# A change to a kernel

A Trainium2 kernel in Tile for eight cores. Each change is traced through the code before it is run; then its result is given, and at the end why.

## The inputs

From the reference program:

~~~python
kernel_name = 'mk_seq_postln_d1_jaxref_r8_39c0b5'
~~~

The reference program's inputs, by name, type and shape, before any split over the cores:

~~~text
L0_attn_x: bfloat16 [1, 2048, 128]
L0_attn_W_dq: bfloat16 [64, 128]
L0_attn_W_uq: bfloat16 [128, 64]
L0_attn_W_dkv: bfloat16 [64, 128]
L0_attn_W_uk: bfloat16 [128, 64]
L0_attn_W_uv: bfloat16 [128, 64]
L0_attn_W_o: bfloat16 [128, 128]
L0_ffn_w_router: bfloat16 [128, 8]
L0_ffn_wi: bfloat16 [8, 128, 512]
L0_ffn_wo: bfloat16 [8, 512, 128]
~~~

## The kernel

This version passes the check below. Lines that stand in the diff are not repeated here, as marked.

~~~python
from concourse import mybir
import concourse.bass as bass
F32 = mybir.dt.float32
BF = mybir.dt.bfloat16
F16 = mybir.dt.float16
I32 = mybir.dt.int32
U32 = mybir.dt.uint32
ALU = mybir.AluOpType
AF = mybir.ActivationFunctionType
AX = mybir.AxisListType
ET = mybir.EngineType
RG = [list(range(8))]
SCALE = 8.0 ** -0.5
EPS = 1e-5
CAP = 80.0
HEAD = 155.0
TOP = 212.0
def input_shard_spec():
    return {"L0_attn_W_o": (("core_a", "core_b", "hbm"), None)}
def exchange(tc, o, i, **k):
    with tc.collective(replica_groups=RG, shared_outs=[o], sems=1) as cc:
        (r,) = cc.sems
        inc = cc.remote_dma_broadcast_einops(o, i, remote_sem=r, **k)
        cc.wait_inc(r, inc, acquire=[o])
def kernel(tc, ins, outs):
    nc = tc.nc
    with tc.sbuf_pool(name="const", bufs=1) as cp, tc.sbuf_pool(name="work", bufs=1) as wp, \
            tc.psum_pool(name="ps", bufs=1) as ps:
        with tc.manual_schedule(engines={ET.PE, ET.Activation, ET.DVE}):
            body(tc, nc, ins, outs[0], cp, wp, ps)
def body(tc, nc, ins, out, cp, wp, ps):
    x = ins["L0_attn_x"]
    V_, A_, T_, G_ = nc.vector, nc.scalar, nc.tensor, nc.gpsimd
    def sb(shape, dt, name):
        return cp.tile(shape, dt, name=name)
    def tmp(shape, dt, name, bufs=2):
        return wp.tile(shape, dt, name=name, tag=name, bufs=bufs)
    def stile():
        return ps.tile([128, 2, 512], F32, name="s", tag="s", bufs=3)
# ... lines 40 to 69 stand in the diff
    iopf = sb([128, 1], F32, "iopf")
    V_.tensor_copy(iopf[:], iop[:])
    idf = sb([128, 128], F32, "idf")
    V_.tensor_scalar(idf[:], ioc[:], iopf[:, 0:1], None, ALU.is_equal)
    idb = sb([128, 128], BF, "idb")
    V_.tensor_copy(idb[:], idf[:])
    PH = sb([128, 4, 32], F16, "PH")
# ... lines 77 to 265 stand in the diff
    Wp = sb([128, 8, 128], BF, "Wp")
    onesb = sb([128, 128], BF, "onesb")
# ... lines 268 to 273 stand in the diff
    nc.sync.dma_start(out=xo[:], in_=x[0, :, :].rearrange("(T p r) c -> p T r c", T=2, r=8)[:, :, bass.ds(pid_s, 1), :])
    nc.sync.dma_start(out=wr[:], in_=ins["L0_ffn_w_router"][:, :])
    for hh in range(2):
        nc.sync.dma_start(out=wi[:, 4 * hh:4 * hh + 4, :],
# ... lines 278 to 339 stand in the diff
                       [[(4 * G + 2, 256, 256, 0), (4 * G + 3, 384, 128, 256)]]]
    def scores(G, unit, last):
        ts = [stile() for _ in unit]
        for t, tile_ in zip(ts, unit):
            for (j, off, wdt, col) in tile_:
                for h in range(2):
                    r = 32 * (2 * (j % 2) * (len(tile_) == 1) + h)
                    T_.matmul(t[:, h, col:col + wdt], KA[r:r + 32, 128 * j:128 * j + 128],
                              QA[r:r + 32, 512 * G + off:512 * G + off + wdt], start=True, stop=True)
                if j == 0 and G == 0:
                    for h in range(2):
                        T_.matmul(t[:, h, 0:128], idb[:], negT[:], start=False, stop=True, skip_group_check=True)
        Ps = []
        for t, tile_ in zip(ts, unit):
            wtot = sum(c[2] for c in tile_)
            P = tmp([128, 2, 512], F32, "P", 8)
            A_.activation(P[:, :, 0:wtot], t[:, :, 0:wtot], AF.Exp, scale=SCALE)
            for (j, off, wdt, col) in tile_:
                if j >= 4 * G and j > 0:
                    eng = V_ if last else G_
                    eng.tensor_tensor(P[:, :, col:col + 128], P[:, :, col:col + 128],
                                      mT[:].unsqueeze(1).to_broadcast([128, 2, 128]), ALU.mult)
            Ps.append(P)
        return Ps
    def pv(G, unit, Ps):
        for P, tile_ in zip(Ps, unit):
# ... lines 366 to 376 stand in the diff
        else:
            V_.tensor_copy(ysb[:], yt[:])
        if G == 1:
            V_.memset(yt[64:128, 0:128], 0.0)
        st["ysb"] = ysb
    def finish_b(G):
        b = G % 2
        ysb = st["ysb"]
        m = mtile()
        mv = m[:, 0:144].rearrange("p (s c) -> p s c", s=8)
        yv = ysb[:].rearrange("p (t s) -> p s t", s=8)
        for a in range(2):
            for S in range(8):
                p0 = 64 * b + 32 * a
                T_.matmul(mv[p0:p0 + 32, S, :], yv[:, S, 32 * a:32 * a + 32], sel[:], start=True, stop=True)
        rng = slice(64 * b, 64 * b + 64)
        mvh = mv[rng].rearrange("p s (h c) -> p s h c", h=2)
        rec = tmp([128, 8, 2], F32, "rec")
        V_.reciprocal(rec[rng], mvh[:, :, :, 8])
        yn = tmp([128, 8, 16], F32, "yn")
# ... lines 397 to 403 stand in the diff
        V_.bn_aggr(mv[:], s6[:])
        lnv = tmp([128, 1], F32, name + "l")
# ... lines 406 to 456 stand in the diff
        for k in range(8):
            T_.matmul(pos[:, 0:16], Wp[:, k, :], MA[:, 7 - k, :], start=k == 0, stop=False)
        for k in range(8):
            T_.matmul(pos[:, 8:16], onesb[:], MA[:, k, 0:8], start=False, stop=k == 7)
        cb2 = tmp([128, 16], F32, "cb2")
        V_.scalar_tensor_tensor(cb2[:], pos[:, 0:16], CAP, gm[:].rearrange("p k e -> p (k e)"), ALU.is_lt, ALU.mult)
        cb = tmp([128, 8], F32, "cb")
        V_.tensor_add(cb[:], cb2[:, 0:8], cb2[:, 8:16])
        mo[T]["cb"] = cb
# ... lines 466 to 472 stand in the diff
            V_.tensor_relu(hT[:], hp)
        mo[T]["h%d" % e] = hT
    def ffn_out(T, e, o):
        hT = mo[T]["h%d" % e]
        for f in range(4):
            T_.matmul(o, hT[:, 128 * f:128 * f + 128], wo[:, e, f, :], start=f == 0, stop=f == 3)
    def combine(T, e, o):
        if e == 0:
            mo[T]["acc"] = tmp([128, 128], F32, "acc")
# ... lines 482 to 493 stand in the diff
        if e % 2 == 0:
            ffn_in(0, e, st["fo"][:, 0, :], False)
        else:
            m = mtile()
            ffn_in(0, e, m[:], False)
    def ffn0_out(e):
# ... lines 500 to 558 stand in the diff
~~~

## The check

Each version is built for the chip and then run in the instruction-level simulator with its race detector on. The run must end, and the outputs must be finite and agree with the reference within bounds. A version can fail by a data race, a semaphore race, a deadlock, NaN or inf, wrong values, a read of memory that it has not written, or a refusal by the build. The simulator fills memory that was never written with NaN and refuses most reads of bytes that still belong to an earlier tile. Tile gives a tile its slot at its first write; tiles of one tag take their slots in the order in which the code first writes them, while other ready work may be reordered; a deadlock over slots is found when the kernel is built.

## Change 1, to the kernel above

~~~diff
--- before.py
+++ after.py
@@ -40,30 +40,27 @@
     def mtile():
         return ps.tile([128, 512], F32, name="m", tag="m", bufs=1)
     iop = sb([128, 1], I32, "iop")
-    G_.iota(iop[:], [[0, 1]], base=0, channel_multiplier=1)
     ioc = sb([128, 128], F32, "ioc")
-    G_.iota(ioc[:], [[1, 128]], base=0, channel_multiplier=0, allow_small_or_imprecise_dtypes=True)
     wuq = sb([128, 64], BF, "wuq")
     wuk = sb([128, 64], BF, "wuk")
     wuv = sb([128, 64], BF, "wuv")
     wdq = sb([64, 128], BF, "wdq")
     wdkv = sb([64, 128], BF, "wdkv")
     wo_s = sb([16, 128], BF, "wo_s")
-    xt = sb([128, 16, 128], BF, "xt")
-    def load_x(eng, g):
-        eng.dma_start(out=xt[:, 4 * g:4 * g + 4, :],
-                      in_=x[0, 512 * g:512 * g + 512, :].rearrange("(p j) c -> p j c", j=4))
+    xt = sb([128, 2, 8, 128], BF, "xt")
+    warm = sb([128, 512], BF, "warm")
+    A_.preload_act_table_set("natural_log_exp_and_others")
     nc.sync.dma_start(out=wuq[:], in_=ins["L0_attn_W_uq"][:, :])
-    A_.dma_start(out=wuk[:], in_=ins["L0_attn_W_uk"][:, :])
+    nc.sync.dma_start(out=wuk[:], in_=ins["L0_attn_W_uk"][:, :])
     nc.sync.dma_start(out=wdq[:], in_=ins["L0_attn_W_dq"][:, :])
-    A_.dma_start(out=wo_s[:], in_=ins["L0_attn_W_o"][:, :])
     nc.sync.dma_start(out=wdkv[:], in_=ins["L0_attn_W_dkv"][:, :])
-    A_.dma_start(out=wuv[:], in_=ins["L0_attn_W_uv"][:, :])
-    load_x(nc.sync, 0)
-    load_x(A_, 1)
-    A_.preload_act_table_set("natural_log_exp_and_others")
-    load_x(nc.sync, 2)
-    load_x(nc.sync, 3)
+    for hf in range(2):
+        nc.sync.dma_start(out=xt[:, hf], in_=x[0, 1024 * hf:1024 * hf + 1024, :].rearrange("(p j) c -> p j c", j=8))
+    V_.memset(warm[:], 0.5)
+    G_.iota(iop[:], [[0, 1]], base=0, channel_multiplier=1)
+    G_.iota(ioc[:], [[1, 128]], base=0, channel_multiplier=0, allow_small_or_imprecise_dtypes=True)
+    G_.dma_start(out=wo_s[:], in_=ins["L0_attn_W_o"][:, :])
+    G_.dma_start(out=wuv[:], in_=ins["L0_attn_W_uv"][:, :])
     pid_v = V_.partition_id()
     pid_g = G_.partition_id()
     pid_s = nc.sync.partition_id()
@@ -77,189 +74,186 @@
     PL = sb([128, 4, 32], F16, "PL")
     G_.memset(PH[:], 0.0)
     G_.memset(PL[:], 0.0)
-    hkm = sb([128, 2, 128], F16, "hkm")
-    G_.memset(hkm[:], 0.0)
-    CP = sb([128, 4, 4, 128], F16, "CP")
-    G_.memset(CP[:], 0.0)
     wdqs = sb([64, 16], F32, "wdqs")
     G_.tensor_copy(wdqs[:], wdq[:, bass.ds(pid_g * 16, 16)])
     wdkv32 = sb([64, 128], F32, "wdkv32")
     G_.tensor_copy(wdkv32[:], wdkv[:])
-    idh = sb([128, 128], F16, "idh")
-    V_.tensor_copy(idh[:], idf[:])
+    CP = sb([128, 4, 4, 128], F16, "CP")
+    G_.memset(CP[:, 1], 0.0)
+    V = sb([128, 16, 2, 9], F32, "V")
+    G_.memset(V[:], 1.0)
     qmi = sb([128, 1], I32, "qmi")
     V_.tensor_single_scalar(qmi[:], iop[:], 31, ALU.bitwise_and)
     qm = sb([128, 1], F32, "qm")
     V_.tensor_copy(qm[:], qmi[:])
     row0 = sb([128, 1], F32, "row0")
-    V_.tensor_single_scalar(row0[:], qm[:], 0.0, ALU.is_equal)
     t0 = sb([128, 1], F32, "t0")
     t1 = sb([128, 1], F32, "t1")
     mnk = sb([128, 1], F32, "mnk")
     mnq = sb([128, 1], F32, "mnq")
-    V_.tensor_single_scalar(t0[:], qm[:], 9.0, ALU.is_ge)
-    V_.tensor_single_scalar(t1[:], qm[:], 17.0, ALU.is_ge)
-    V_.tensor_sub(mnk[:], t1[:], t0[:])
-    V_.tensor_add(mnk[:], mnk[:], row0[:])
-    V_.tensor_single_scalar(mnq[:], t1[:], -1.0, ALU.mult)
+    idh = sb([128, 128], F16, "idh")
+    WSC = ps.tile([128, 512], F32, name="yt", tag="yt", bufs=1)
+    def keep_warm(n, cols=512, dst=None):
+        for _ in range(n):
+            T_.matmul((WSC if dst is None else dst)[:, 0:cols], warm[:, 0:128], warm[:, 0:cols], start=True, stop=True)
+    keep_warm(4)
     m = mtile()
     T_.matmul(m[0:64, 0:128], wuq[:], idb[:], start=True, stop=True)
     T_.matmul(m[0:64, 128:192], wuq[:], wuk[:], start=True, stop=True)
-    T_.matmul(m[:, 192:208], wo_s[:], idb[0:16, 0:16], start=True, stop=True)
+    keep_warm(1, 256)
     U = sb([64, 64], F32, "U")
     V_.tensor_copy(U[:], m[0:64, 128:192])
-    woT = sb([128, 16], BF, "woT")
-    A_.activation(woT[:], m[:, 192:208], AF.Copy)
     uqs = sb([64, 16], BF, "uqs")
     V_.tensor_copy(uqs[:], m[0:64, bass.ds(pid_v * 16, 16)])
-    m = mtile()
-    T_.matmul(m[0:64, 0:16], U[:], wdqs[:], start=True, stop=True)
-    T_.matmul(m[0:64, 16:32], wuv[:], woT[:], start=True, stop=True)
-    kv = sb([64, 32], F32, "kv")
-    V_.tensor_copy(kv[:], m[0:64, 0:32])
-    xT = sb([128, 2048], BF, "xT")
-    def transpose_x(g, s, bank):
-        sv = s[:, bank, :].rearrange("c (p j) -> c j p", j=4)
-        for j in range(4):
-            T_.matmul(sv[:, j, :], xt[:, 4 * g + j, :], idb[:], start=True, stop=True)
     w = mtile()
+    T_.matmul(w[0:64, 64:80], U[:], wdqs[:], start=True, stop=True)
     T_.matmul(w[:, 0:16], wdq[:], uqs[:], start=True, stop=True)
-    T_.matmul(w[:, 16:48], wdkv32[:], kv[:], start=True, stop=True)
+    keep_warm(1, 256)
+    kv = sb([64, 16], F32, "kv")
+    V_.tensor_copy(kv[:], w[0:64, 64:80])
+    T_.matmul(w[:, 16:32], wdkv32[:], kv[:], start=True, stop=True)
+    keep_warm(2)
     w4 = w[:, 0:32].rearrange("p (g d) -> p g d", g=4).unsqueeze(2).to_broadcast([128, 4, 3, 8])
     PH4 = PH[:, :, 1:25].rearrange("p g (a d) -> p g a d", a=3)
     PL4 = PL[:, :, 1:25].rearrange("p g (a d) -> p g a d", a=3)
     V_.tensor_copy(PH4, w4)
-    WNh = sb([128, 48], F16, "WNh")
-    A_.activation(WNh[:], w[:, 0:48], AF.Copy)
     V_.tensor_tensor(PL4, w4, PH4, ALU.subtract)
-    WNl = sb([128, 48], F16, "WNl")
-    V_.tensor_tensor(WNl[:], w[:, 0:48], WNh[:], ALU.subtract)
-    sx = stile()
-    transpose_x(0, sx, 0)
-    transpose_x(1, sx, 1)
-    A_.activation(xT[:, 0:512], sx[:, 0, :], AF.Copy)
-    V_.tensor_copy(xT[:, 512:1024], sx[:, 1, :])
+    V_.tensor_single_scalar(row0[:], qm[:], 0.0, ALU.is_equal)
+    xT = sb([128, 2048], BF, "xT")
+    def transpose_x(g, dst):
+        hf, lo = g // 2, 64 * (g % 2)
+        sv = dst.rearrange("c (p j) -> c j p", j=8)
+        for j in range(8):
+            T_.matmul(sv[:, j, :], xt[lo:lo + 64, hf, j, :], idb[lo:lo + 64, lo:lo + 64], start=True, stop=True)
     QA = sb([128, 2048], F16, "QA")
     KA = sb([128, 2048], F16, "KA")
-    V = sb([128, 16, 2, 9], F32, "V")
-    G_.memset(V[:], 1.0)
-    yt = ps.tile([128, 512], F32, name="yt", tag="yt", bufs=1)
-    V_.memset(yt[:], 0.0)
     WT = {0: PH, 1: PL}
-    def project(s, bank, qk, G):
+    def project(dst, qk, G):
         cols = slice(512 * G, 512 * G + 512)
         for n in range(2):
             for par in range(2):
-                T_.matmul(s[64 * par:64 * par + 64, bank, :],
+                T_.matmul(dst[64 * par:64 * par + 64, :],
                           WT[n][:, 2 * qk:2 * qk + 2, :].rearrange("p h c -> p (h c)"), xT[:, cols],
                           start=n == 0, stop=n == 1)
-    def norms(pr, kx_prev):
-        m = mtile()
-        mv = m[:, 0:384].rearrange("p (b c) -> p b c", b=8)
-        for b in range(8):
-            blk = 8 * pr + b
-            for n, W_ in enumerate((WNh, WNl)):
-                T_.matmul(mv[:, b, :], xT[:, 128 * blk:128 * blk + 128], W_[:], start=n == 0, stop=n == 1)
-        V_.tensor_copy(V[:, 8 * pr:8 * pr + 8, :, 0:8], mv[:, :, 32:48].rearrange("p b (h d) -> p b h d", h=2))
-        qk = tmp([128, 8, 32], F32, "qk")
-        V_.tensor_copy(qk[:], mv[:, :, 0:32])
+    kxs = []
+    def norm_a(blocks, nv):
+        nb = len(blocks)
+        for n_, blk in enumerate(blocks):
+            T_.matmul(nv[:, 32 * n_:32 * n_ + 32], xT[:, 128 * blk:128 * blk + 128], PH[:, :, 1:9],
+                      start=True, stop=True)
         sq = tmp([128, 8, 32], F32, "sq")
-        G_.tensor_tensor(sq[:], qk[:], qk[:], ALU.mult)
-        n2 = tmp([128, 8, 4], F32, "n2")
-        V_.reduce_sum(n2[:], sq[:].rearrange("p b (g d) -> p b g d", g=4), axis=AX.X)
+        return sq, nb
+    def norm_b(sq, nb):
+        n2 = tmp([128, 4, nb], F32, f"n2{nb}")
+        V_.reduce_sum(n2[:].rearrange("p g b -> p b g"), sq[:, 0:nb].rearrange("p b (g d) -> p b g d", g=4), axis=AX.X)
         return n2
-    def norms2(n2, kx_prev):
-        m = mtile()
-        nk = tmp([128, 8, 2], F32, "nk")
-        V_.tensor_copy(nk[:], n2[:, :, 2:4])
-        T_.matmul(m[0:16, 0:128], nk[:].rearrange("p b h -> p (b h)"), idf[:], start=True, stop=True)
+    def norm_c(n2, nb, nv):
+        T_.matmul(nv[0:2 * nb, 256:384], n2[:, 2:4, :].rearrange("p h b -> p (h b)"), idf[:], start=True, stop=True)
         km = tmp([16, 1], F32, "km")
-        V_.reduce_max(km[:], m[0:16, 0:128], axis=AX.X)
-        return km, n2
-    def norms3(km, n2, kx_prev):
-        m = mtile()
-        kmb = tmp([16, 128], F32, "kmb")
-        V_.tensor_copy(kmb[:], km[:, 0:1].to_broadcast([16, 128]))
-        T_.matmul(m[:, 0:16], kmb[:], idf[0:16, 0:16], start=True, stop=True)
-        kx = sb([128, 2], F32, f"kx{0 if kx_prev is None else 1}")
-        V_.reduce_max(kx[:], m[:, 0:16].rearrange("p (b h) -> p h b", h=2), axis=AX.X)
-        if kx_prev is not None:
-            V_.tensor_tensor(kx[:], kx[:], kx_prev[:], ALU.max)
+        V_.reduce_max(km[0:2 * nb], nv[0:2 * nb, 256:384], axis=AX.X)
+        return km
+    def norm_d(km, nb, nv):
+        T_.matmul(nv[:, 384:384 + 2 * nb], km[0:2 * nb, 0:1].to_broadcast([2 * nb, 128]), idf[0:2 * nb, 0:2 * nb],
+                  start=True, stop=True)
+        kx = sb([128, 2], F32, f"kx{len(kxs)}")
+        V_.reduce_max(kx[:], nv[:, 384:384 + 2 * nb].rearrange("p (h b) -> p h b", h=2), axis=AX.X)
+        if kxs:
+            V_.tensor_tensor(kx[:], kx[:], kxs[-1][:], ALU.max)
+        kxs.append(kx)
+    def norm_e(n2, nb):
+        eng = G_
         b2 = tmp([128, 8, 2], F32, "b2")
-        V_.tensor_tensor(b2[:], n2[:, :, 0:2], kx[:].unsqueeze(1).to_broadcast([128, 8, 2]), ALU.mult)
+        eng.tensor_tensor(b2[:, 0:nb], n2[:, 0:2, :].rearrange("p h b -> p b h"), kxs[-1][:].unsqueeze(1).to_broadcast([128, nb, 2]), ALU.mult)
+        b9 = tmp([128, 8, 2], F32, "b9")
+        eng.tensor_single_scalar(b9[:, 0:nb], b2[:, 0:nb], 9.05, ALU.mult)
         bi = tmp([128, 8, 2], I32, "bi")
-        V_.tensor_single_scalar(bi[:], b2[:].bitcast(I32), 1, ALU.logical_shift_right)
+        V_.tensor_single_scalar(bi[:, 0:nb], b9[:, 0:nb].bitcast(I32), 1, ALU.logical_shift_right)
         bs = tmp([128, 8, 2], I32, "bs")
-        V_.tensor_single_scalar(bs[:], bi[:], 0x1FC00000, ALU.add)
-        return kx, bs
+        V_.tensor_single_scalar(bs[:, 0:nb], bi[:, 0:nb], 0x1FC00000, ALU.add)
+        return bs
     def sample(G, hq, dst):
-        for i in range(4):
-            if G == 0 and i == 0:
-                continue
-            T_.matmul(dst[:, 128 * i:128 * i + 128], hq[:, 128 * i:128 * i + 128],
-                      hkm[:, :, 0:64], start=True, stop=True)
+        for i in range(1 if G == 0 else 0, 4):
+            for h in range(2):
+                T_.matmul(dst[:, 128 * i + 64 * h:128 * i + 64 * h + 64], hq[32 * h:32 * h + 32, 128 * i:128 * i + 128],
+                          hk0[32 * h:32 * h + 32, 0:64], start=True, stop=True)
     def sample0(hq, dst):
-        T_.matmul(dst[:, 0:256], hq[:, 0:128], hkm[:].rearrange("p h k -> p (h k)"), start=True, stop=True)
         for h in range(2):
+            T_.matmul(dst[:, 128 * h:128 * h + 128], hq[32 * h:32 * h + 32, 0:128], hk0[32 * h:32 * h + 32, 0:128],
+                      start=True, stop=True)
             T_.matmul(dst[:, 128 * h:128 * h + 128], idb[:], negm[:], start=False, stop=True, skip_group_check=True)
-    def refpoint(G, dst, bs, dst0=None):
-        cm = tmp([128, 4, 2], F32, "cm")
-        i0 = 0 if dst0 is None else 1
+    def ref_max(cm, dst, i0):
         V_.reduce_max(cm[:, i0:4].rearrange("p i h -> p (i h)"),
                       dst[:, 128 * i0:512].rearrange("p (i h k) -> p (i h) k", i=4 - i0, h=2), axis=AX.X)
-        if dst0 is not None:
-            V_.reduce_max(cm[:, 0, :], dst0[:, 0:256].rearrange("p (h k) -> p h k", h=2), axis=AX.X)
+    def ref_place(G, cm, bs, b0):
+        i0 = 1 if G == 0 else 0
         cr = tmp([128, 4, 2], F32, "cr")
-        b0 = 4 * (G % 2)
-        V_.scalar_tensor_tensor(cr[:, i0:4], bs[:].bitcast(F32)[:, b0 + i0:b0 + 4, :], -(TOP + HEAD), cm[:, i0:4],
+        V_.scalar_tensor_tensor(cr[:, i0:4], bs[:].bitcast(F32)[:, b0 + i0:b0 + 4, :], -3 * (TOP + HEAD), cm[:, i0:4],
                                 ALU.add, ALU.max)
-        if dst0 is not None:
+        if i0:
             V_.tensor_copy(cr[:, 0, :], cm[:, 0, :])
         V_.tensor_scalar(CP[:, G].rearrange("p i (a h z) -> p i a h z", a=2, h=2)[:, :, :, :, 0],
-                         cr[:].unsqueeze(2).to_broadcast([128, 4, 2, 2]), -1.0, -HEAD, ALU.mult, ALU.add)
-    def place_ref(G, sq_, bank):
+                         cr[:].unsqueeze(2).to_broadcast([128, 4, 2, 2]), -1.0 / 3, -HEAD, ALU.mult, ALU.add)
+    def place_ref(G, dst):
         for i in range(4):
-            T_.matmul(sq_[:, bank, 128 * i:128 * i + 128], CP[:, G, i, :], idh[:], start=False, stop=True,
+            T_.matmul(dst[:, 128 * i:128 * i + 128], CP[:, G, i, :], idh[:], start=False, stop=True,
                       skip_group_check=True)
     def low(dst, hi, mn, src):
         V_.scalar_tensor_tensor(dst, hi, mn[:, 0:1], src, ALU.mult, ALU.add)
+    def hik(dst, src, act):
+        if act:
+            A_.activation(dst, src, AF.Identity, bias=row0[:, 0:1])
+        else:
+            V_.tensor_scalar(dst, src, row0[:, 0:1], None, ALU.add)
+    def hiq(dst, src, act):
+        if act:
+            A_.activation(dst, src, AF.Copy)
+        else:
+            V_.tensor_copy(dst, src)
+    def qc(G):
+        return slice(512 * G, 512 * G + 512)
     negm = sb([128, 128], BF, "negm")
     negT = sb([128, 128], BF, "negT")
-    hk = sb([128, 2, 512], F16, "hk")
-    hq = sb([128, 2, 512], F16, "hq")
-    sk = stile()
-    sq_ = stile()
-    project(sk, 0, 1, 0)
-    A_.activation(hk[:, 0, :], sk[:, 0, :], AF.Identity, bias=row0[:, 0:1])
-    project(sq_, 1, 0, 1)
-    V_.tensor_copy(hq[:, 1, :], sq_[:, 1, :])
-    for h in range(2):
-        for par in range(2):
-            p0 = 64 * par + 32 * h
-            (A_.activation if 0 else G_.tensor_single_scalar)(hkm[p0:p0 + 32, h, :], hk[p0:p0 + 32, 0, 0:128],
-                                                               1.0 / 6.0, ALU.mult)
-    low(KA[:, 0:512], hk[:, 0, :], mnk, sk[:, 0, :])
-    n2 = norms(0, None)
-    km, n2 = norms2(n2, None)
-    ss = stile()
-    sample(1, hq[:, 1, :], ss[:, 0, :])
-    kx0, bs = norms3(km, n2, None)
-    refpoint(1, ss[:, 0, :], bs)
-    project(sk, 1, 1, 1)
-    A_.activation(hk[:, 1, :], sk[:, 1, :], AF.Identity, bias=row0[:, 0:1])
-    place_ref(1, sq_, 1)
-    low(QA[:, 512:1024], hq[:, 1, :], mnq, sq_[:, 1, :])
-    low(KA[:, 512:1024], hk[:, 1, :], mnk, sk[:, 1, :])
-    project(sq_, 0, 0, 0)
-    A_.activation(hq[:, 0, :], sq_[:, 0, :], AF.Copy)
-    V_.tensor_scalar(negm[:], ioc[:], iopf[:, 0:1], -1e30, ALU.is_gt, ALU.mult)
-    V_.tensor_scalar(negT[:], ioc[:], iopf[:, 0:1], -1e30, ALU.is_lt, ALU.mult)
-    sample(0, hq[:, 0, :], ss[:, 1, :])
-    m = mtile()
-    sample0(hq[:, 0, :], m)
-    refpoint(0, ss[:, 1, :], bs, m)
-    place_ref(0, sq_, 0)
-    low(QA[:, 0:512], hq[:, 0, :], mnq, sq_[:, 0, :])
+    hk0 = sb([128, 512], F16, "hk0")
+    hk1 = sb([128, 512], F16, "hk1")
+    hq0 = sb([128, 512], F16, "hq0")
+    hq1 = sb([128, 512], F16, "hq1")
+    sA = stile()
+    transpose_x(0, sA[:, 0, :])
+    transpose_x(1, sA[:, 1, :])
+    A_.activation(xT[:, 0:512], sA[:, 0, :], AF.Copy)
+    V_.tensor_copy(xT[:, 512:1024], sA[:, 1, :])
+    keep_warm(1)
+    sA = stile()
+    project(sA[:, 0, :], 1, 0)
+    hik(hk0[:], sA[:, 0, :], True)
+    project(sA[:, 1, :], 0, 1)
+    hiq(hq1[:], sA[:, 1, :], False)
+    nv = WSC
+    sq, nb = norm_a(range(8), nv)
+    A_.activation(sq[:].rearrange("p b c -> p (b c)"), nv[:, 0:256], AF.Square)
+    V_.tensor_single_scalar(t0[:], qm[:], 9.0, ALU.is_ge)
+    V_.tensor_single_scalar(t1[:], qm[:], 17.0, ALU.is_ge)
+    n2 = norm_b(sq, 8)
+    ms = mtile()
+    sample(1, hq1, ms[:])
+    km = norm_c(n2, 8, nv)
+    cm1 = tmp([128, 4, 2], F32, "cm")
+    V_.tensor_sub(mnk[:], t1[:], t0[:])
+    V_.tensor_add(mnk[:], mnk[:], row0[:])
+    V_.tensor_single_scalar(mnq[:], t1[:], -1.0, ALU.mult)
+    norm_d(km, 8, nv)
+    ref_max(cm1, ms, 0)
+    bs = norm_e(n2, 8)
+    V_.tensor_copy(idh[:], idf[:])
+    ref_place(1, cm1, bs, 4)
+    sB = stile()
+    project(sB[:, 0, :], 1, 1)
+    hik(hk1[:], sB[:, 0, :], True)
+    low(KA[:, qc(0)], hk0[:], mnk, sA[:, 0, :])
+    project(sB[:, 1, :], 0, 0)
+    hiq(hq0[:], sB[:, 1, :], True)
+    place_ref(1, sA[:, 1, :])
+    low(QA[:, qc(1)], hq1[:], mnq, sA[:, 1, :])
     sel = sb([128, 18], F32, "sel")
     mT = sb([128, 128], F32, "mT")
     W15 = sb([128, 15, 128], BF, "W15")
@@ -268,6 +262,8 @@
     epst = sb([128, 1], F32, "epst")
     wr = sb([128, 8], BF, "wr")
     wr32 = sb([128, 8], F32, "wr32")
+    wrc = sb([128, 8], F32, "wrc")
+    cen = sb([128, 128], F32, "cen")
     xo = sb([128, 2, 128], BF, "xo")
     wi = sb([128, 8, 512], BF, "wi")
     wo = sb([128, 8, 4, 128], BF, "wo")
@@ -278,62 +274,109 @@
                           in_=ins["L0_ffn_wi"][4 * hh:4 * hh + 4].rearrange("e h f -> h e f"))
         nc.sync.dma_start(out=wo[:, 4 * hh:4 * hh + 4, :, :],
                           in_=ins["L0_ffn_wo"][4 * hh:4 * hh + 4].rearrange("e (p f) h -> p e f h", f=4))
+    G_.memset(CP[:, 0], 0.0)
     G_.tensor_scalar(mT[:], ioc[:], iopf[:, 0:1], None, ALU.is_ge)
+    G_.memset(CP[:, 2:4], 0.0)
+    G_.memset(epst[:], EPS)
     strict = sb([128, 128], BF, "strict")
+    G_.tensor_scalar(strict[:], ioc[:], iopf[:, 0:1], None, ALU.is_gt)
+    G_.tensor_copy(W15[:, 0:8, :], strict[:].unsqueeze(1).to_broadcast([128, 8, 128]))
     incl = sb([128, 128], BF, "incl")
-    G_.tensor_scalar(strict[:], ioc[:], iopf[:, 0:1], None, ALU.is_gt)
-    G_.tensor_scalar(incl[:], ioc[:], iopf[:, 0:1], None, ALU.is_ge)
-    G_.tensor_copy(W15[:, 0:8, :], strict[:].unsqueeze(1).to_broadcast([128, 8, 128]))
+    G_.tensor_copy(incl[:], mT[:])
     G_.tensor_copy(W15[:, 8:15, :], incl[:].unsqueeze(1).to_broadcast([128, 7, 128]))
     G_.tensor_copy(Wp[:].rearrange("p s q -> p (s q)"),
                    W15[:].rearrange("p s q -> p (s q)")[:, bass.ds(pid_g * 128, 1024)])
     G_.memset(onesb[:], 1.0)
-    G_.memset(epst[:], EPS)
     G_.tensor_copy(wr32[:], wr[:])
+    G_.tensor_single_scalar(cen[:], idf[:], 1.0 / 128, ALU.subtract)
     hbi = sb([128, 1], I32, "hbi")
     hb = sb([128, 1], F32, "hb")
     tgt = sb([128, 1], F32, "tgt")
+    WVh = sb([128, 16], F16, "WVh")
+    WVl = sb([128, 16], F16, "WVl")
+    woT = sb([128, 16], BF, "woT")
+    kvv = sb([64, 16], F32, "kvv")
     def consts():
         V_.tensor_scalar(hbi[:], iop[:], 5, 1, ALU.logical_shift_right, ALU.bitwise_and)
         V_.tensor_copy(hb[:], hbi[:])
         V_.scalar_tensor_tensor(tgt[:], hb[:], 9.0, qm[:], ALU.mult, ALU.add)
         V_.scalar_tensor_tensor(tgt[:], t0[:], -100.0, tgt[:], ALU.mult, ALU.add)
         V_.tensor_scalar(sel[:], ioc[:, 0:18], tgt[:, 0:1], None, ALU.is_equal)
+    def router_const():
+        m = mtile()
+        T_.matmul(m[:, 0:8], cen[:], wr32[:], start=True, stop=True)
+        V_.tensor_copy(wrc[:], m[:, 0:8])
+    def value_weights():
+        m = mtile()
+        T_.matmul(m[:, 0:16], wo_s[:], idb[0:16, 0:16], start=True, stop=True)
+        V_.tensor_copy(woT[:], m[:, 0:16])
+        T_.matmul(m[0:64, 16:32], wuv[:], woT[:], start=True, stop=True)
+        V_.tensor_copy(kvv[:], m[0:64, 16:32])
+        T_.matmul(m[:, 32:48], wdkv32[:], kvv[:], start=True, stop=True)
+        V_.tensor_copy(WVh[:], m[:, 32:48])
+        V_.tensor_tensor(WVl[:], m[:, 32:48], WVh[:], ALU.subtract)
+    def values(b0, nb):
+        m = mtile()
+        for n_ in range(nb):
+            blk = b0 + n_
+            for n, W_ in enumerate((WVh, WVl)):
+                T_.matmul(m[:, 16 * n_:16 * n_ + 16], xT[:, 128 * blk:128 * blk + 128], W_[:], start=n == 0, stop=n == 1)
+        V_.tensor_copy(V[:, b0:b0 + nb, :, 0:8], m[:, 0:16 * nb].rearrange("p (b h d) -> p b h d", b=nb, h=2))
     st = {}
-    def late_xT():
-        sx = stile()
-        transpose_x(2, sx, 0)
-        transpose_x(3, sx, 1)
-        V_.tensor_copy(xT[:, 1024:2048], sx[:].rearrange("p a b -> p (a b)"))
-    def late_k():
-        sk = stile()
-        project(sk, 0, 1, 2)
-        project(sk, 1, 1, 3)
-        skf = sk[:].rearrange("p a b -> p (a b)")
-        hk_ = tmp([128, 1024], F16, "hk2", 1)
-        V_.tensor_scalar(hk_[:], skf, row0[:, 0:1], None, ALU.add)
-        low(KA[:, 1024:2048], hk_[:], mnk, skf)
-    def late_n1():
-        st["n2"] = norms(1, kx0)
-    def late_n2():
-        st["km"], _ = norms2(st["n2"], kx0)
-    def late_n3():
-        _, st["bs"] = norms3(st["km"], st["n2"], kx0)
-    def late_q():
-        sq_ = stile()
-        project(sq_, 1, 0, 3)
-        project(sq_, 0, 0, 2)
-        hq_ = tmp([128, 2, 512], F16, "hq2", 1)
-        V_.tensor_copy(hq_[:, 1, :], sq_[:, 1, :])
-        V_.tensor_copy(hq_[:, 0, :], sq_[:, 0, :])
-        st["sq"], st["hq"] = sq_, hq_
-    def late_s(G):
-        m = mtile()
-        sample(G, st["hq"][:, G % 2, :], m[:])
-        refpoint(G, m[:], st["bs"])
-    def late_p(G):
-        place_ref(G, st["sq"], G % 2)
-        low(QA[:, 512 * G:512 * G + 512], st["hq"][:, G % 2, :], mnq, st["sq"][:, G % 2, :])
+    def late_xT(g):
+        m = mtile()
+        transpose_x(g, m[:])
+        V_.tensor_copy(xT[:, qc(g)], m[:])
+    def group0_sample():
+        V_.tensor_scalar(negm[:], ioc[:], iopf[:, 0:1], -1e30, ALU.is_gt, ALU.mult)
+        V_.tensor_scalar(negT[:], ioc[:], iopf[:, 0:1], -1e30, ALU.is_lt, ALU.mult)
+        cm = tmp([128, 4, 2], F32, "cm")
+        m = mtile()
+        sample(0, hq0, m[:])
+        ref_max(cm, m, 1)
+        m = mtile()
+        sample0(hq0, m[:])
+        V_.reduce_max(cm[:, 0, :], m[:, 0:256].rearrange("p (h k) -> p h k", h=2), axis=AX.X)
+        ref_place(0, cm, bs, 0)
+    def group0_place():
+        place_ref(0, sB[:, 1, :])
+        low(QA[:, qc(0)], hq0[:], mnq, sB[:, 1, :])
+    def late_project(G):
+        s = stile()
+        hk_ = tmp([128, 512], F16, "hkl", 1)
+        hq_ = tmp([128, 512], F16, "hql", 1)
+        project(s[:, 0, :], 1, G)
+        project(s[:, 1, :], 0, G)
+        hik(hk_[:], s[:, 0, :], False)
+        low(KA[:, qc(G)], hk_[:], mnk, s[:, 0, :])
+        hiq(hq_[:], s[:, 1, :], False)
+        st["s"], st["hq"] = s, hq_
+    def late_norm_a(G):
+        m = mtile()
+        sq, nb = norm_a(range(4 * G, 4 * G + 4), m[:])
+        nqk = tmp([128, 128], F32, "nqk")
+        V_.tensor_copy(nqk[:], m[:, 0:128])
+        G_.tensor_tensor(sq[:, 0:4].rearrange("p b c -> p (b c)"), nqk[:], nqk[:], ALU.mult)
+        st["n2"] = norm_b(sq, 4)
+        st["nm"] = m
+    def late_norm_c(G):
+        st["km"] = norm_c(st["n2"], 4, st["nm"])
+    def late_norm_d(G):
+        norm_d(st["km"], 4, st["nm"])
+        st["bs"] = norm_e(st["n2"], 4)
+    def late_sample(G):
+        cm = tmp([128, 4, 2], F32, "cm")
+        m = mtile()
+        sample(G, st["hq"], m[:])
+        ref_max(cm, m, 0)
+        ref_place(G, cm, st["bs"], 0)
+    def late_place(G):
+        place_ref(G, st["s"][:, 1, :])
+        low(QA[:, qc(G)], st["hq"][:], mnq, st["s"][:, 1, :])
+    def start_yt():
+        st["yt"] = ps.tile([128, 512], F32, name="yt", tag="yt", bufs=1)
+        V_.memset(st["yt"][:], 0.0)
+        low(KA[:, qc(1)], hk1[:], mnk, sB[:, 0, :])
     def units(G):
         full = [[[(j, 0, 512, 0)], [(j + 1, 0, 512, 0)]] for j in range(0, 4 * G, 2)]
         return full + [[[(4 * G, 0, 512, 0)], [(4 * G + 1, 128, 384, 0)]],
@@ -366,11 +409,12 @@
             for (j, off, wdt, col) in tile_:
                 for h in range(2):
                     r = 32 * (2 * (j % 2) + h)
-                    T_.matmul(yt[r:r + 9, off:off + wdt], V[:, j, h, :], P[:, h, col:col + wdt],
+                    T_.matmul(st["yt"][r:r + 9, off:off + wdt], V[:, j, h, :], P[:, h, col:col + wdt],
                               start=j < 2, stop=j >= 4 * G + 2)
     Y = sb([128, 2, 8, 16], F32, "Y")
     def finish_a(G, last):
         ysb = tmp([128, 512], F32, "ysb")
+        yt = st["yt"]
         if last:
             A_.activation(ysb[:, 0:256], yt[:, 0:256], AF.Copy)
             V_.tensor_copy(ysb[:, 256:512], yt[:, 256:512])
@@ -397,7 +441,7 @@
         V_.tensor_tensor(yn[rng].rearrange("p s (h d) -> p s h d", h=2), mvh[:, :, :, 0:8],
                          rec[rng].unsqueeze(3).to_broadcast([64, 8, 2, 8]), ALU.mult)
         exchange(tc, Y[rng, G // 2], yn[rng], rearrange="R p S c -> S p R c")
-    def layernorm(dst, z, name):
+    def ln_stats(z, name):
         s6 = tmp([128, 6], F32, name + "s")
         V_.bn_stats(s6[:], z)
         mv = tmp([128, 2], F32, name + "m")
@@ -406,51 +450,62 @@
         A_.activation(lnv[:], mv[:, 1:2], AF.Ln, bias=epst[:, 0:1])
         r = tmp([128, 1], F32, name + "r")
         A_.activation(r[:], lnv[:], AF.Exp, scale=-0.5)
+        return mv, r
+    def ln_apply(dst, z, mv, r):
         V_.tensor_scalar(dst, z, mv[:, 0:1], r[:, 0:1], ALU.subtract, ALU.mult)
     x1 = sb([128, 2, 128], F32, "x1")
     OUT = sb([128, 2, 128], BF, "OUT")
     ALLO = sb([128, 2, 8, 128], BF, "ALLO")
     mo = [dict(), dict()]
-    def moe_ln(T):
+    def moe_z(T):
         z = tmp([128, 128], F32, "z")
         V_.tensor_add(z[:], Y[:, T].rearrange("p r c -> p (r c)"), xo[:, T, :])
-        layernorm(x1[:, T, :], z[:], "ln1")
-    def moe_tr(T):
-        m = mtile()
-        T_.matmul(m[:, 0:128], x1[:, T, :], idf[:], start=True, stop=True)
-        xT32 = tmp([128, 128], F32, "xT32")
-        V_.tensor_copy(xT32[:], m[:, 0:128])
-        xTb = tmp([128, 128], BF, "xTb")
-        V_.tensor_copy(xTb[:], xT32[:])
-        mo[T].update(xT32=xT32, xTb=xTb)
+        m = mtile()
+        T_.matmul(m[:, 0:128], z[:], idf[:], start=True, stop=True)
+        mo[T].update(z=z, zm=m)
+    def moe_zT(T):
+        zT = tmp([128, 128], F32, "zT")
+        V_.tensor_copy(zT[:], mo[T]["zm"][:, 0:128])
+        mo[T]["lnm"], mo[T]["lnr"] = ln_stats(mo[T]["z"][:], "ln1")
+        m = mtile()
+        T_.matmul(m[:, 0:8], zT[:], wrc[:], start=True, stop=True)
+        mo[T]["lg"] = m
     def moe_route(T):
-        m = mtile()
-        T_.matmul(m[:, 0:8], mo[T]["xT32"][:], wr32[:], start=True, stop=True)
         lg = tmp([128, 8], F32, "lg")
-        V_.tensor_copy(lg[:], m[:, 0:8])
+        V_.tensor_copy(lg[:], mo[T]["lg"][:, 0:8])
         mx = tmp([128, 8], F32, "mx")
         ix = tmp([128, 8], U32, "ix")
         V_.max_with_indices(mx[:], ix[:], lg[:])
         ixf = tmp([128, 2], F32, "ixf")
         V_.tensor_copy(ixf[:], ix[:, 0:2])
         mk = tmp([128, 2, 8], BF, "mk")
-        for k in range(2):
-            V_.tensor_scalar(mk[:, k, :], ioc[:, 0:8], ixf[:, k:k + 1], None, ALU.is_equal)
+        V_.tensor_tensor(mk[:], ioc[:, 0:8].unsqueeze(1).to_broadcast([128, 2, 8]),
+                         ixf[:].unsqueeze(2).to_broadcast([128, 2, 8]), ALU.is_equal)
         MA = tmp([128, 8, 16], BF, "MA")
         exchange(tc, MA[:], mk[:].rearrange("p k e -> p (k e)"), repeat="R p c -> S p R c")
+        ln_apply(x1[:, T, :], mo[T]["z"][:], mo[T]["lnm"], mo[T]["lnr"])
+        m = mtile()
+        T_.matmul(m[:, 0:128], x1[:, T, :], idf[:], start=True, stop=True)
+        xTb = tmp([128, 128], BF, "xTb")
+        if T == 1:
+            A_.activation(xTb[:], m[:, 0:128], AF.Copy)
+        else:
+            V_.tensor_copy(xTb[:], m[:, 0:128])
+        mo[T].update(MA=MA, mk=mk, mx=mx, xTb=xTb)
+    def moe_gates(T):
+        mx, mk, r = mo[T]["mx"], mo[T]["mk"], mo[T]["lnr"]
         nmx = tmp([128, 1], F32, "nmx")
-        V_.tensor_single_scalar(nmx[:], mx[:, 0:1], -1.0, ALU.mult)
+        V_.tensor_scalar(nmx[:], mx[:, 0:1], r[:, 0:1], -1.0, ALU.mult, ALU.mult)
         ex = tmp([128, 8], F32, "ex")
         sm = tmp([128, 1], F32, "sm")
-        A_.activation(ex[:], mx[:], AF.Exp, bias=nmx[:, 0:1], accum_out=sm[:])
+        A_.activation(ex[:], mx[:], AF.Exp, bias=nmx[:, 0:1], scale=r[:, 0:1], accum_out=sm[:])
         rs = tmp([128, 1], F32, "rs")
         V_.reciprocal(rs[:], sm[:])
         gt = tmp([128, 2], F32, "gt")
         V_.tensor_scalar(gt[:], ex[:, 0:2], rs[:, 0:1], None, ALU.mult)
         gm = tmp([128, 2, 8], F32, "gm")
-        for k in range(2):
-            V_.tensor_scalar(gm[:, k, :], mk[:, k, :], gt[:, k:k + 1], None, ALU.mult)
-        mo[T].update(MA=MA, gm=gm)
+        V_.tensor_tensor(gm[:], mk[:], gt[:].unsqueeze(2).to_broadcast([128, 2, 8]), ALU.mult)
+        mo[T]["gm"] = gm
     def moe_pos(T):
         MA, gm = mo[T]["MA"], mo[T]["gm"]
         pos = mtile()
@@ -466,7 +521,7 @@
     def ffn_in(T, e, hp, act):
         for f in range(4):
             T_.matmul(hp[:, 128 * f:128 * f + 128], wi[:, e, f::4], mo[T]["xTb"][:], start=True, stop=True)
-        hT = tmp([128, 512], BF, "hT", 4)
+        hT = tmp([128, 512], BF, "hT", 6)
         if act:
             A_.activation(hT[:], hp, AF.Relu)
         else:
@@ -482,12 +537,12 @@
         acc = mo[T]["acc"]
         V_.scalar_tensor_tensor(acc[:], o, mo[T]["cb"][:, e:e + 1], x1[:, T, :] if e == 0 else acc[:], ALU.mult, ALU.add)
     def moe_end(T):
-        layernorm(OUT[:, T, :], mo[T]["acc"][:], "ln2")
+        acc = mo[T]["acc"]
+        mv, r = ln_stats(acc[:], "ln2")
+        ln_apply(OUT[:, T, :], acc[:], mv, r)
         exchange(tc, ALLO[:, T], OUT[:, T, :], repeat="R p c -> S p R c")
-        ov = out[0, 1024 * T:1024 * T + 1024, :].rearrange("(p r) c -> p (r c)", r=8)
-        iv = ALLO[:, T].rearrange("p r c -> p (r c)")
-        nc.sync.dma_start(out=ov[0:64], in_=iv[0:64])
-        (nc.sync if T == 0 else A_).dma_start(out=ov[64:128], in_=iv[64:128])
+        nc.sync.dma_start(out=out[0, 1024 * T:1024 * T + 1024, :].rearrange("(p r) c -> p (r c)", r=8),
+                          in_=ALLO[:, T].rearrange("p r c -> p (r c)"))
     def ffn0_in(e):
         if e % 4 == 0:
             st["fo"] = stile()
@@ -500,59 +555,80 @@
         o = st["fo"][:, 1, 128 * (e % 4):128 * (e % 4) + 128]
         ffn_out(0, e, o)
         combine(0, e, o)
-    steps = [(G, u) for G in (1, 0, 3, 2) for u in units(G)]
+    def L(f, *a):
+        return lambda: f(*a)
+    steps = [(G, u) for G in (1, 0, 2, 3) for u in units(G)]
     fills = {
-        0: [consts, late_xT],
-        1: [late_k],
-        2: [late_n1],
-        3: [late_n2, late_q],
-        4: [late_n3, lambda: late_s(3)],
-        5: [lambda: late_p(3)],
-        6: [lambda: finish_b(1), lambda: late_s(2)],
-        7: [lambda: late_p(2)],
-        8: [lambda: finish_b(0)],
-        9: [lambda: moe_ln(0)],
-        10: [lambda: moe_tr(0)],
-        11: [lambda: moe_route(0)],
-        12: [],
-        13: [lambda: moe_pos(0), lambda: ffn0_in(0)],
-        14: [lambda: ffn0_in(1), lambda: ffn0_out(0)],
-        15: [lambda: ffn0_in(2), lambda: ffn0_out(1)],
-        16: [lambda: finish_b(3), lambda: ffn0_in(3), lambda: ffn0_out(2), lambda: ffn0_out(3)],
-        17: [lambda: ffn0_in(4), lambda: ffn0_in(5)],
-        18: [lambda: ffn0_out(4), lambda: ffn0_in(6), lambda: ffn0_out(5)],
-        19: [lambda: ffn0_in(7), lambda: ffn0_out(6), lambda: ffn0_out(7)],
+        0: [value_weights, start_yt, L(values, 0, 8), consts],
+        1: [group0_sample],
+        2: [group0_place, L(late_xT, 2)],
+        3: [L(late_project, 2)],
+        4: [L(late_norm_a, 2), L(late_norm_c, 2), L(late_norm_d, 2)],
+        5: [L(late_sample, 2), L(late_place, 2), L(values, 8, 4)],
+        6: [L(finish_b, 1), L(late_xT, 3)],
+        7: [L(late_project, 3)],
+        8: [L(finish_b, 0), L(late_norm_a, 3), L(late_norm_c, 3)],
+        9: [L(late_norm_d, 3), L(late_sample, 3), router_const],
+        10: [L(late_place, 3), L(values, 12, 4), L(moe_z, 0)],
+        11: [L(moe_zT, 0)],
+        12: [L(moe_route, 0)],
+        13: [L(finish_b, 2), L(moe_gates, 0), L(ffn0_in, 0)],
+        14: [L(moe_pos, 0), L(ffn0_in, 1), L(ffn0_out, 0)],
+        15: [L(ffn0_in, 2), L(ffn0_out, 1)],
+        16: [L(ffn0_in, 3), L(ffn0_out, 2)],
+        17: [L(ffn0_out, 3), L(ffn0_in, 4), L(ffn0_in, 5)],
+        18: [L(ffn0_out, 4), L(ffn0_in, 6), L(ffn0_out, 5)],
+        19: [L(ffn0_in, 7), L(ffn0_out, 6)],
     }
     N = len(steps)
     Pq = {}
     for k in range(N + 2):
         if k < N:
             Pq[k] = scores(*steps[k], last=k >= N - 2)
-            for f in fills.get(k, []):
-                f()
         if k >= 2:
             G, u = steps[k - 2]
             pv(G, u, Pq.pop(k - 2))
             if k - 1 >= N or steps[k - 1][0] != G:
                 finish_a(G, k - 1 >= N)
-    finish_b(2)
+        for f in fills.get(k, []):
+            f()
+    finish_b(3)
+    ffn0_out(7)
     moe_end(0)
-    moe_ln(1)
-    moe_tr(1)
+    keep_warm(6, dst=st["yt"])
+    moe_z(1)
+    moe_zT(1)
     moe_route(1)
-    O = stile()
-    hp = [None] * 4
-    for e in range(8):
-        if e % 4 == 0:
-            s1 = stile()
-            s2 = stile()
-            hp = [s1[:, 0, :], s1[:, 1, :], s2[:, 0, :], s2[:, 1, :]]
-        ffn_in(1, e, hp[e % 4], e % 2 == 0)
-        if e >= 2:
-            ffn_out(1, e - 2, O[:, (e - 2) // 4, 128 * ((e - 2) % 4):128 * ((e - 2) % 4) + 128])
+    moe_gates(1)
+    s1, s2, O = stile(), stile(), stile()
+    hp = [s1[:, 0, :], s1[:, 1, :], s2[:, 0, :], s2[:, 1, :]]
+    def o1(e):
+        return O[:, e // 4, 128 * (e % 4):128 * (e % 4) + 128]
+    for e in range(4):
+        ffn_in(1, e, hp[e], e % 2 == 0)
+    ffn_out(1, 0, o1(0))
+    ffn_out(1, 1, o1(1))
+    s1, s2 = stile(), stile()
+    hp = [s1[:, 0, :], s1[:, 1, :], s2[:, 0, :], s2[:, 1, :]]
+    ffn_in(1, 4, hp[0], True)
+    ffn_in(1, 5, hp[1], False)
+    ffn_out(1, 2, o1(2))
+    ffn_out(1, 3, o1(3))
+    ffn_in(1, 6, hp[2], True)
+    ffn_in(1, 7, hp[3], False)
     moe_pos(1)
-    for e in (6, 7):
-        ffn_out(1, e, O[:, 1, 128 * (e % 4):128 * (e % 4) + 128])
-    for e in range(8):
-        combine(1, e, O[:, e // 4, 128 * (e % 4):128 * (e % 4) + 128])
+    for e in range(4, 8):
+        ffn_out(1, e, o1(e))
+    cb = mo[1]["cb"]
+    tt = sb([128, 5, 128], F32, "tt")
+    for e in range(3):
+        A_.activation(tt[:, e, :], o1(e), AF.Copy, scale=cb[:, e:e + 1])
+    V_.scalar_tensor_tensor(tt[:, 3, :], o1(3), cb[:, 3:4], x1[:, 1, :], ALU.mult, ALU.add)
+    V_.tensor_scalar(tt[:, 4, :], o1(4), cb[:, 4:5], None, ALU.mult)
+    V_.scalar_tensor_tensor(tt[:, 3, :], o1(5), cb[:, 5:6], tt[:, 3, :], ALU.mult, ALU.add)
+    V_.scalar_tensor_tensor(tt[:, 4, :], o1(6), cb[:, 6:7], tt[:, 4, :], ALU.mult, ALU.add)
+    V_.scalar_tensor_tensor(tt[:, 3, :], o1(7), cb[:, 7:8], tt[:, 3, :], ALU.mult, ALU.add)
+    acc = tmp([128, 128], F32, "acc")
+    V_.reduce_sum(acc[:], tt[:].rearrange("p e c -> p c e"), axis=AX.X)
+    mo[1]["acc"] = acc
     moe_end(1)
~~~

### Trace

1. Hunks in order.
 - Loads: `xt` becomes `[128, 2, 8, 128]`, filled by two sync DMAs. `warm` is added, and `wo_s` and `wuv` move to the GpSimd queue.
 - Setup: `hkm` is dropped. `WSC` takes tag `yt` (1 slot). Value weights leave the prologue, and `CP` is cleared in three pieces.
 - `transpose_x` works on 64 partitions. `norms*` become `norm_a` to `norm_e`, and `sample`/`sample0` take 32-row operands from `hk0` and `hq`.
 - Prologue: `sA`, `sA`, `sB` (tag `s`, 3 slots of 2 banks), `ms` (tag `m`, 1 slot of 1 bank).
 - Later: `cen`, `wrc`, `value_weights`, `values`, `late_*`, `start_yt`; `pv` and `finish_a` read `st["yt"]`.
 - Router: `moe_z`, `moe_zT`, `moe_route`, `moe_gates`; `hT` gets 6 slots.
 - Order: groups run (1, 0, 2, 3), fills run after `pv`, and there is a new tail with `tt`.

2. Input layout. Partition p of half hf holds rows 1024·hf + 8p + j. Group g=1 has hf=0, lo=64, rows 512..1023. `dst.rearrange("c (p j) -> c j p", j=8)` gives 64 columns of stride 8, and eight j fill 512. The operands `xt[lo:lo + 64, hf, j, :]` and `idb[lo:lo + 64, lo:lo + 64]` share start partition 64. Row tiles 0 and 64 write different banks, `sA[:, 0, :]` and `sA[:, 1, :]`. Each late call uses one row tile in its own `m`. This closes.

3. Tag `yt`. Do `WSC` and `st["yt"]` overlap in the single slot? The last `WSC` read is in `norm_d(km, 8, nv)`, `V_.reduce_max(kx[:], nv[:, 384:400])`. The new tile is first written by `V_.memset(st["yt"][:], 0.0)` in fill 0, later on the same engine's order. The first `pv` comes at k=2. Closed.

4. Tag `s`. The prologue writes `sA`, `sA`, `sB`. `sB` stays until `group0_place` in fill 2. Steps 0, 1 and 2 need two tiles each, leaving two slots that each `exp` returns. The passing kernel held `st["sq"]` from fill 3 to fill 7 across two-tile steps, so free-slot reuse suffices. `late_project(2)` holds a slot over steps 4 and 5, and `late_project(3)` over 8 to 10. No cycle appears.

5. Tag `m`, one slot. `nm` from `late_norm_a(3)` in fill 8 is last used by `late_norm_d(3)`, first in fill 9, before `late_sample` takes a tile. `zm` made at the end of fill 10 is read first in fill 11. `lg` from fill 11 is read first in fill 12. `finish_b(2)` is in fill 13. Clean.

6. Data order over 20 steps (4, 2, 6, 8). Step 2 reads `KA` blocks 4 and 5, written in `start_yt`, fill 0. Step 4 reads `QA[:, qc(0)]` from fill 2. Step 6 reads `QA[:, qc(2)]` from fill 5, step 12 `QA[:, qc(3)]` from fill 10. `values(8, 4)` in fill 5 precedes the `pv` of step 10; `values(12, 4)` in fill 10 precedes step 18. `finish_a` fires at k=5, 7, 13, 21, and `finish_b` follows in fills 6, 8, 13 and after the loop. Nothing is unwritten here.

7. Scaling of the reference point. The old `hkm` held hk/6, and the 128-row contraction summed two parity copies, giving score/3. Now the raw score is used with sqrt(9.05·b2) ≈ 3·bound, offset -3·(TOP+HEAD), and final factor -1/3. These agree.

8. The new `sample`, by hand for `sample(1, hq1, ms[:])`. At i=0, h=0 the operands are `hq[0:32, 0:128]` and `hk0[0:32, 0:64]`, output `ms[:, 0:64]`. At i=0, h=1 they are `hq[32:64, 0:128]` and `hk0[32:64, 0:64]`, output `ms[:, 64:128]`. At i=3, h=1 the output is `ms[:, 448:512]`. Here `ms` is `[128, 512]` F32, exactly one 2 KiB bank, and every output covers all 128 partitions.

9. Are those matmuls kept apart? With K=32 at start partitions 0 and 32 they are row tiles (0, 0) and (32, 0). The Trainium skill's TensorE page says matmuls in distinct row groups run concurrently, starting about 4 ns apart. Its PSUM page says different row tiles may not access one bank at once, software must order them, and four or more fp32 columns per matmul raise the collision error. Each output here has 64 columns. Disjoint columns do not help.

10. Could Tile order them? Within one tile, two TensorE instructions get queue order only, which does not cover different row tiles of one tiling mode. No semaphore or instruction on another engine stands between h=0 and h=1: both read `hq1` and `hk0`, long ready, and `stop=True` waits for nothing. The removed version used `hq[:, ...]` against `hkm[:, :, 0:64]`, 128 rows, a single row tile; that protection went with `hkm`. The unchanged `scores` writes `t[:, h, ...]`, one bank per h.

11. Same shape elsewhere. `sample(0, hq0, m[:])` does it for i=1..3, and `late_sample` for groups 2 and 3. `sample0` puts a full 128-row `idb` matmul between its two h, which occupies all row groups. `place_ref` contracts 128 rows.

12. Remaining places. `norm_d` broadcasts `km` over columns at start partition 0. The 6 `hT` slots cover `ffn_in(1, 0..5)`, and slot 0 is freed by `ffn_out(1, 0, ...)` before expert 6. `gm` and `mk` use SBUF operands. `wrc` exists in fill 9, before fill 11. `keep_warm(6, dst=st["yt"])` follows the last `finish_a` read. None fails earlier.

13. Weighing. Slots, data order and arithmetic hold on the printed lines. The fault met first is in the prologue: row tiles 0 and 32 writing one PSUM bank back to back with no wait, four pairs in a row, on every schedule. The forecast is a PSUM bank conflict reported as a data race.

Verdict before the run: it fails with a data race (chance of passing: 14 in 100).

### Result

The version failed with a data race.

~~~text
concourse.bass_interp.WorkerRaceCondition: Worker process crashed during simulation: 1 (exit code 1), 2 (exit code 1), 3 (exit code 1), 4 (exit code 1), 5 (exit code 1), 6 (exit code 1), 7 (exit code 1), 8 (exit code 1)
Worker 1 raised bass_rust.PsumBankConflict: PSUM bank conflict (core 0): PE WRITE(m_240) and the earlier PE WRITE(m_240) both use PSUM bank 1, partitions 0-31, and nothing orders them: the earlier instruction is PE instruction #92 and engine PE is only synchronized with PE instructions through #74. PSUM collision: two Tensor Engine matmuls from different row tiles (stationary operands at SBUF partitions 0 and 32, tiling mode 32x128) write the same PSUM bank quadrant (partitions 0-127 and 0-127) without ordering. The PE array runs different row tiles of one tiling mode concurrently; on trn2 thi [cut]
Prior Instruction I-241 :  PE Matmult out=[dt.float32@m_240_set:[[512, 128], [1, 64]]] in=[dt.float16@hk0_191_set:[[512, 32], [1, 64]], dt.float16@hq1_194_set:[[512, 32], [1, 128]]] start_tensor_calc=True stop_tensor_calc=True tile_size=(32, 128) tile_position=(0, 0) ldweights=False  layer=timed_kernel
Current Instruction I-242 :  PE Matmult out=[dt.float32@m_240_set+64:[[512, 128], [1, 64]]] in=[dt.float16@hk0_191_set+16384:[[512, 32], [1, 64]], dt.float16@hq1_194_set+16384:[[512, 32], [1, 128]]] start_tensor_calc=True stop_tensor_calc=True tile_size=(32, 128) tile_position=(32, 0) ldweights=False  layer=timed_kernel
Prior Instruction Traceback:
File "kernel.py", line 30, in kernel
body(tc, nc, ins, outs[0], cp, wp, ps)
File "kernel.py", line 238, in body
sample(1, hq1, ms[:])
File "kernel.py", line 177, in sample
T_.matmul(dst[:, 128 * i + 64 * h:128 * i + 64 * h + 64], hq[32 * h:32 * h + 32, 128 * i:128 * i + 128],
Current Instruction Tracebac
~~~

## Trying a fix

Steps 8 to 10: `sample(1, hq1, ms[:])` at i=0 gives I-241 and I-242, both 64 columns of `m_240`, row tiles (0, 0) and (32, 0). One row tile must produce both heads, so a zero-masked 64-row key operand serves `sample` and `sample0`; separate banks would need scarce slots.

~~~diff
--- before.py
+++ after.py
@@ -174,11 +174,9 @@
     def sample(G, hq, dst):
         for i in range(1 if G == 0 else 0, 4):
-            for h in range(2):
-                T_.matmul(dst[:, 128 * i + 64 * h:128 * i + 64 * h + 64], hq[32 * h:32 * h + 32, 128 * i:128 * i + 128],
-                          hk0[32 * h:32 * h + 32, 0:64], start=True, stop=True)
+            T_.matmul(dst[:, 128 * i:128 * i + 128], hq[0:64, 128 * i:128 * i + 128],
+                      hkm[:, :, 0:64], start=True, stop=True)
     def sample0(hq, dst):
+        T_.matmul(dst[:, 0:256], hq[0:64, 0:128], hkm[:].rearrange("p h k -> p (h k)"), start=True, stop=True)
         for h in range(2):
-            T_.matmul(dst[:, 128 * h:128 * h + 128], hq[32 * h:32 * h + 32, 0:128], hk0[32 * h:32 * h + 32, 0:128],
-                      start=True, stop=True)
             T_.matmul(dst[:, 128 * h:128 * h + 128], idb[:], negm[:], start=False, stop=True, skip_group_check=True)
     def ref_max(cm, dst, i0):
@@ -215,4 +213,6 @@
     negT = sb([128, 128], BF, "negT")
     hk0 = sb([128, 512], F16, "hk0")
+    hkm = sb([64, 2, 128], F16, "hkm")
+    V_.memset(hkm[:], 0.0)
     hk1 = sb([128, 512], F16, "hk1")
     hq0 = sb([128, 512], F16, "hq0")
@@ -229,4 +229,6 @@
     project(sA[:, 1, :], 0, 1)
     hiq(hq1[:], sA[:, 1, :], False)
+    for h in range(2):
+        V_.tensor_copy(hkm[32 * h:32 * h + 32, h, :], hk0[32 * h:32 * h + 32, 0:128])
     nv = WSC
     sq, nb = norm_a(range(8), nv)
~~~

Every sampling matmul now starts at partition 0, so no two row tiles meet in `m`. The zero rows remove the other head and 64 rows give each score once, matching the factor -1/3. `hkm` adds 512 bytes per partition and no PSUM slot; its memset and copies stay on `V_`. The remaining risk is a fault later in this large change that the collision hid, such as slots of tag `s` or a remote exchange. Chance of passing: 80 in 100.

The patched version passed the check.

With the sampling matmuls changed, the check finds no further fault; the patched version was not run on a chip. The patch cures it: each sampling matmul now starts at partition 0, so no two of them come from different row tiles of one tiling mode, and the `idb` matmul of `sample0` takes all 128 rows. It gives up the split into per-head row tiles, and adds a memset and two copies on `V_`. The `sample0` hunk was never tested alone, and the printed code shows no other place to mend.

## Why change 1 failed

The deciding rule is on the Trainium skill's PSUM page: different row tiles may not access one bank at once, and software must order them. Before the change, `hkm` with its 128 rows kept each sampling matmul in a single row tile, so queue order was enough. A chip is harmed too: the page measures error 1004 at four or more fp32 columns, and 64 are written.

The trace in hindsight. The forecast was right. Steps 8 to 10 decided it: they found the row tiles, the shared bank and the missing order. The result settles that queue order does not cover these two PE writes. The form of `sample0` that step 11 names was not run, since the simulation stopped at the first pair; the patched version has neither form, in `sample0` or in the calls for the other groups. In step 7 the score has to be read as the 32-row product, which holds the 8 channels of a head three times (`a=3`); that is why it goes with three times the bound. The checks of slots, reads and scaling in steps 3 to 7 and 12 are consistent with the patched version, which passed with the slots, the fill order and the factors 9.05 and -1/3 unchanged.

To carry over. When matmuls with fewer than 128 rows start at different partitions, check whether two from different row tiles of one tiling mode write the same PSUM bank and quadrant. If they do, even in disjoint columns, something beyond queue order must keep them apart.
